# A change to a kernel

A Trainium2 kernel in raw Bass. Each change is traced through the code before it is run; then its result is given, and at the end why.

## The inputs

The reference program's inputs, by name, type and shape:

~~~text
x: float32 [6250, 256]
src: int32 [100000]
dst: int32 [100000]
edge_attr_256: float32 [100000, 256]
edge_attr_64: float32 [100000, 64]
edge_weight: float32 [100000]
L0_gnn_W: float32 [256, 256]
L0_gnn_att_src: float32 [4, 64]
L0_gnn_att_dst: float32 [4, 64]
L0_gnn_bias: float32 [256]
L0_gnn_prelu_a: float32 [1]
L1_gnn_W1: float32 [256, 256]
L1_gnn_b1: float32 [256]
L1_gnn_W2: float32 [256, 256]
L1_gnn_b2: float32 [256]
L1_gnn_gamma: float32 [256]
L1_gnn_beta: float32 [256]
L2_gnn_W: float32 [256, 256]
L2_gnn_b: float32 [256]
L3_gnn_Wq: float32 [256, 256]
L3_gnn_bq: float32 [256]
L3_gnn_Wk: float32 [256, 256]
L3_gnn_bk: float32 [256]
L3_gnn_Wv: float32 [256, 256]
L3_gnn_bv: float32 [256]
L3_gnn_We: float32 [64, 32]
L3_gnn_be: float32 [32]
L3_gnn_Wo: float32 [256, 256]
L3_gnn_bo: float32 [256]
L3_gnn_ln1_g: float32 [256]
L3_gnn_ln1_b: float32 [256]
L3_gnn_ln2_g: float32 [256]
L3_gnn_ln2_b: float32 [256]
L3_gnn_W1: float32 [256, 1024]
L3_gnn_b1: float32 [1024]
L3_gnn_W2: float32 [1024, 256]
L3_gnn_b2: float32 [256]
L3_gnn_alpha: float32 [1]
L3_gnn_beta: float32 [1]
~~~

## The kernel

This version passes the check below. Parts that the changes do not touch are left out, as marked.

~~~python
import numpy as np
from contextlib import ExitStack, contextmanager
import concourse.bass as bass
from concourse import mybir
F32 = mybir.dt.float32
I32 = mybir.dt.int32
BF16 = mybir.dt.bfloat16
ALU = mybir.AluOpType
ACT = mybir.ActivationFunctionType
AX = mybir.AxisListType
P = 128
N = 6250
E = 100000
D = 256
# ... lines 15 to 21 left out
STEPS = -(-(EDGE_TILES + NODE_TILES - 1) // (GROUP * RING)) * GROUP * RING
# ... lines 23 to 31 left out
BIG = 1.0e30
# ... lines 33 to 36 left out
    def sem(name):
        held.append(nc.alloc_semaphore(name=name))
        return held[-1]
# ... lines 40 to 44 left out
    def __init__(self, eng, sem, base=0):
        self.eng, self.sem, self.base, self.n = eng, sem, base, 0
    def tick(self, ins):
        ins.then_inc(self.sem, 1)
        self.n += 1
        return ins
# ... lines 51 to 95 left out
    def sb(name, shape, dt=F32):
        return ctx.enter_context(nc.sbuf_tensor(name, shape, dt))
    def dram(name, shape, dt=F32):
        return nc.dram_tensor(name, shape, dt, kind="Internal").ap()
    k.lane = sb("lane", [P, 1])
    k.iota = sb("iota", [P, P])
    k.ident = sb("ident", [P, P])
# ... lines 103 to 112 left out
    k.psum = ctx.enter_context(nc.psum_tensor("psum", [P, 8, 512], F32))
# ... lines 114 to 152 left out
def transpose_pair(pe, psum_bank, rows, ident, halves=2):
# ... lines 154 to 158 left out
def prepare(nc, k, src, dst, weight, gcn_bias, x, w, att_src, att_dst, bias):
    with ExitStack() as ctx:
        def sb(name, shape, dt=F32):
            return ctx.enter_context(nc.sbuf_tensor(name, shape, dt))
        sem = ctx.enter_context(semaphores(nc))
# ... lines 164 to 195 left out
        link = sb("p_link", [1, 4, STEPS])
# ... lines 197 to 251 left out
        def _(pool):
# ... lines 253 to 265 left out
            pool.dma_start(k.rows_link.rearrange("(o a) s -> o a s", o=1), link[:]).then_inc(tables_stored, 16)
# ... lines 267 to 275 left out
        def _(act):
            act.dma_start(bias_row[:], gcn_bias.partition_broadcast(P)).then_inc(bias_landed, 16)
            act.wait_ge(bias_landed, 16)
            for half in k.gcn[1].rearrange("(h t p) d -> h p t d", h=2, p=P):
                act.dma_start(half, bias_row[:].unsqueeze(1).to_broadcast([P, NT // 2, D])).then_inc(table_out, 16)
            act.wait_ge(zeroed, 1)
            for table in k.gcn[2:]:
                for half in table.rearrange("(h t p) d -> h p t d", h=2, p=P):
                    act.dma_start(half, zero[:].unsqueeze(1).to_broadcast([P, NT // 2, D])).then_inc(table_out, 16)
# ... lines 285 to 293 left out
        def _(dve):
# ... lines 295 to 323 left out
            ch.tick(dve.tensor_scalar(k.anti[:], k.iota[:], k.lane[:, 0:1], float(P - 1), ALU.add, ALU.is_equal))
# ... lines 325 to 336 left out
            ch.then(dve.tensor_tensor(last[:], ps[0:NODE_TILES, 0, 0:1], k.lane[0:NODE_TILES, :], ALU.add))
# ... lines 338 to 362 left out
            ch.tick(dve.tensor_scalar(k.first_gap[:], k.dloc[:], 0.0, -BIG, ALU.is_lt, ALU.mult))
            ch.then(dve.tensor_scalar(k.last_gap[:], k.dloc[:], float(P - 1), -BIG, ALU.is_gt, ALU.mult))
# ... lines 365 to 387 left out
            ch.tick(dve.tensor_scalar(flat(mask[:]), flat(dlocbuf[:]), 0.0, -BIG, ALU.is_lt, ALU.mult))
            ch.then(dve.tensor_scalar(flat(above[:]), flat(dlocbuf[:]), float(P - 1), -BIG, ALU.is_gt, ALU.mult))
# ... lines 390 to 393 left out
            ch.then(dve.tensor_scalar(stop[:, :, 1:P], stop[:, :, 1:P], -BIG, None, ALU.mult))
            dve.sem_inc(stop_ready, 1)
            ch.wait()
            ch.tick(dve.tensor_scalar(k.first_gap[:], k.first_gap[:], -BIG, None, ALU.mult))
            ch.tick(dve.tensor_scalar(k.last_gap[:], k.last_gap[:], -BIG, None, ALU.mult))
            ch.then(dve.tensor_tensor(joint[:, 1:STEPS], ends[:, 0, 1:STEPS], ends[:, 1, 0:STEPS - 1], ALU.not_equal))
            ch.then(dve.tensor_scalar(joint[:, 1:STEPS], joint[:, 1:STEPS], -BIG, None, ALU.mult))
            ch.then(dve.tensor_tensor(ends[:, 0, :], ends[:, 0, :], ends[:, 1, :], ALU.not_equal))
            ch.then(dve.tensor_scalar(ends[:, 0, :], ends[:, 0, :], -BIG, None, ALU.mult))
            ch.tick(dve.tensor_tensor(link[:, 0, :], ends[:, 0, :], joint[:, 0:STEPS], ALU.min))
            ch.tick(dve.tensor_tensor(link[:, 1, :], ends[:, 0, ::-1], joint[:, STEPS:0:-1], ALU.min))
            ch.tick(dve.tensor_copy(link[:, 2, :], joint[:, 0:STEPS]))
            ch.then(dve.tensor_copy(link[:, 3, :], joint[:, STEPS:0:-1]))
# ... lines 407 to 424 left out
        def _(pe):
# ... lines 426 to 469 left out
            for it in passes(pe, NODE_PASSES):
                for b in range(PAIRS):
# ... lines 472 to 474 left out
                    transpose_pair(pe, k.psum[:, TURN_BANK + b % BANKS], xin[b], k.ident[:]).then_inc(turned, 1)
# ... lines 476 to 484 left out
def gat_edges(nc, k):
    H = 4
    SB = P // H
# ... lines 488 to 490 left out
    W = D + 2 * H + 1
    T = SB + 1
    NADD = SB + 2
    SETUP = 5
    with ExitStack() as ctx:
        def sb(name, shape, dt=F32):
            return ctx.enter_context(nc.sbuf_tensor(name, shape, dt))
        sem = ctx.enter_context(semaphores(nc))
        idx = [sb(f"e0_idx{u}", [P, SB], I32) for u in range(2)]
        rows = [sb(f"e0_rows{u}", [P, SB, W]) for u in range(2)]
# ... lines 501 to 504 left out
        join = [sb(f"e0_join{u}", [1, 2, H, T]) for u in range(2)]
        gap = [sb(f"e0_gap{u}", [1, 2, H, SB]) for u in range(2)]
        far = [sb(f"e0_far{u}", [1, 2, H, T]) for u in range(2)]
        logit = sb("e0_logit", [P, H, SB])
        local = sb("e0_local", [P, P])
        links = sb("e0_links", [1, 2, H, SB])
        step_down = sb("e0_step_down", [1, H])
# ... lines 512 to 515 left out
        scale = sb("e0_scale", [P, H])
# ... lines 517 to 521 left out
        (spread_ready, looked_up, logit_ready, turned, local_ready, ends_ready, links_ready, step_ready, shrink_ready,
         back_ready, arg_ready, weight_ready, weighed, half_weighed, onehot_ready, summed, added, chain, cleared, half_cleared) = (
             sem(f"e0_{n}") for n in (
                 "spread_ready", "looked_up", "logit_ready", "turned", "local_ready", "ends_ready", "links_ready",
                 "step_ready", "shrink_ready", "back_ready", "arg_ready", "weight_ready", "weighed", "half_weighed", "onehot_ready",
                 "summed", "added", "chain", "cleared", "half_cleared"))
# ... lines 528 to 531 left out
        def _(sp):
            sp.wait_ge(cleared, SETUP)
            for it in ends_apart(sp, ROUNDS):
                for u in range(2):
# ... lines 536 to 540 left out
                    for a in range(2):
                        at = n * SB if a == 0 else (STEPS - SB) - n * SB
                        for to, row, lo in ((join, a, 1), (gap, 2 + a, 0)):
                            sp.dma_start(to[u][0:1, a, :, lo:lo + SB],
                                         k.rows_link[row:row + 1, bass.ds(at, SB)].unsqueeze(1)
                                         .to_broadcast([1, H, SB])).then_inc(tables_landed[u], 16)
# ... lines 547 to 566 left out
        def _(act):
            for u in range(2):
                act.copy(idx[u][:], k.src_idx[:, u * SB:(u + 1) * SB]).then_inc(idx_ready, 1)
            def weigh(n, u, q):
                for s in range(q * GROUP, (q + 1) * GROUP):
                    for h in range(H // 2, H):
                        at = slice(h * (D // H), (h + 1) * (D // H))
                        ins = act.activation(rows[u][:, s, at], rows[u][:, s, at], ACT.Copy,
                                             scale=rows[u][:, s, D + h:D + h + 1])
                ins.then_inc(half_weighed, 1)
            for it in ends_apart(act, ROUNDS):
                for u in range(2):
                    n = it * 2 + u
                    start = isinstance(it, int) and it == 0 and u == 0
                    for q in range(GB):
                        if not start:
                            if q == 0:
                                act.wait_ge(weight_ready, 2 * n)
# ... lines 585 to 588 left out
                        if q == 5:
                            act.wait_ge(step_ready, n + 1)
                            act.activation(shrink[:], step_down[:], ACT.Exp).then_inc(shrink_ready, 1)
                    act.wait_ge(arg_ready, n + 1)
                    act.activation(k.psum[:, WEIGHT, 0:P], logit[:].rearrange("p h s -> p (h s)"), ACT.Exp
                                   ).then_inc(weight_ready, 1)
                    act.activation(by_step(rows[u][:, :, D:D + H]), logit[:], ACT.Exp).then_inc(weight_ready, 1)
            act.wait_ge(weight_ready, 2 * BLOCKS)
# ... lines 597 to 599 left out
        def _(pe):
# ... lines 601 to 613 left out
            def add_up(n, u, q):
# ... lines 615 to 617 left out
                for s in range(GROUP):
                    pe.wait_ge(added, n * NADD + q * GROUP + s + (3 if q else 1))
                    pe.matmul(k.psum[:, s, 0:W], onehot[q % 2][:, s, :], rows[u][:, q * GROUP + s, :],
# ... lines 621 to 625 left out
            for it in ends_apart(pe, ROUNDS):
                for u in range(2):
# ... lines 628 to 630 left out
                    for q in range(GB):
                        if not start:
                            add_up(n - 1, 1 - u, q)
                        if q == 3:
                            pe.wait_ge(logit_ready, n + 1)
                            pe.transpose(k.psum[:, TURN, 0:P], logit[:].rearrange("p h s -> p (h s)"), k.ident[:]
                                         ).then_inc(turned, 1)
                        if q == 4:
                            pe.wait_ge(local_ready, n + 1)
                            pe.matmul(k.psum[0:1, TURN, P:2 * P], local[:, P - 1:P], k.ident[:], start=True, stop=True)
                            pe.matmul(k.psum[0:1, TURN, 2 * P:3 * P], local[:, 0:1], k.anti[:], start=True, stop=True
                                      ).then_inc(ends_ready, 1)
                            pe.transpose(k.psum[:, BACK, 0:P], local[:], k.ident[:])
# ... lines 644 to 658 left out
        def _(dve):
            OPS = 13
            dve.sem_inc(spread_ready, RING)
            dve.sem_inc(added, GROUP)
# ... lines 663 to 665 left out
            for u in range(2):
                setup.tick(dve.memset(join[u][:], -BIG))
                setup.tick(dve.memset(far[u][:], -BIG))
            setup.wait()
            assert setup.n == SETUP
            dve.wait_ge(half_cleared, 1)
            def spread_group(n, u, q):
# ... lines 673 to 675 left out
                if q == 0:
                    dve.tensor_scalar(first[u][:], drow[0][:, 0:1], k.lane[:, 0:1], None, ALU.is_equal)
                dve.tensor_scalar(spread[q % 2][:], drow[q % RING][:], k.lane[:, 0:1], None, ALU.is_equal
# ... lines 679 to 684 left out
            def weigh(n, u, q):
                if q == 0:
                    dve.wait_ge(weight_ready, 2 * n + 2)
# ... lines 688 to 690 left out
                dve.tensor_tensor(half, half, w.unsqueeze(3).to_broadcast([P, GROUP, H // 2, D // H]), ALU.mult
                                  ).then_inc(weighed, 1)
            def rescale(n, j):
                at = k.acc[:, bass.ds(j, 1), :].rearrange("p o w -> p (o w)")
                dve.wait_ge(added, n * NADD + GROUP)
                dve.tensor_tensor(at[:, 0:D].rearrange("p (h c) -> p h c", h=H),
                                  at[:, 0:D].rearrange("p (h c) -> p h c", h=H),
                                  scale[:].unsqueeze(2).to_broadcast([P, H, D // H]), ALU.mult).then_inc(added, 1)
                dve.tensor_tensor(at[:, D:D + H], at[:, D:D + H], scale[:], ALU.mult).then_inc(added, 1)
            def add_group(n, q, js):
                for s in range(GROUP):
                    st = q * GROUP + s
                    dve.wait_ge(summed, n * SB + st + 1 + 2 * SB)
                    dve.wait_ge(added, n * NADD + 2 + st + GROUP)
                    at = k.acc[:, bass.ds(js[st % 16], 1), :].rearrange("p o w -> p (o w)")
                    dve.tensor_tensor(at, at, k.psum[:, s, 0:W], ALU.add).then_inc(added, 1)
# ... lines 707 to 716 left out
            def local_max(n, it, u, ch):
                dve.wait_ge(turned, n + 1)
                dve.wait_ge(tables_landed[u], (it + 1) * (16 * (H + 4)))
                ch.then(dve.tensor_tensor_scan(local[:], stop[u][:, 0:P], k.psum[:, TURN, 0:P], -BIG,
                                               ALU.add, ALU.max))
                dve.tensor_tensor_scan(local[:, ::-1], stop[u][:, P:0:-1], local[:, ::-1], -BIG, ALU.add, ALU.max
                                       ).then_inc(local_ready, 1)
            def link_steps(n, u, ch):
                dve.wait_ge(ends_ready, n + 1)
                ends = k.psum[0:1, TURN, P:3 * P].rearrange("o (a h s) -> o a h s", a=2, h=H)
                ch.tick(dve.tensor_copy(far[u][:, 0, :, 0], far[1 - u][:, 0, :, SB]))
                ch.then(dve.tensor_copy(far[u][:, :, :, 1:T], ends))
                ch.then(dve.tensor_tensor_scan(far[u][:].rearrange("o a h s -> o (a h s)"),
                                               join[u][:].rearrange("o a h s -> o (a h s)"),
                                               far[u][:].rearrange("o a h s -> o (a h s)"), -BIG, ALU.add, ALU.max))
                dve.tensor_tensor(links[:], far[u][:, :, :, 0:SB], gap[u][:], ALU.add).then_inc(links_ready, 1)
                ch.then(dve.tensor_tensor(step_down[:], far[u][:, 0, :, 0], far[u][:, 1, ::-1, SB], ALU.subtract))
                dve.tensor_scalar(step_down[:], step_down[:], 0.0, None, ALU.min).then_inc(step_ready, 1)
            def find_top(n, u, ch):
                dve.wait_ge(back_ready, n + 1)
                steps = bass.ds(n * SB, SB)
                wide = lambda t: t[:, steps].unsqueeze(1).to_broadcast([P, H, SB])
                per_head = lambda t: t.rearrange("p (h s) -> p h s", h=H)
                ch.tick(dve.tensor_tensor(reach[:, 0], per_head(k.psum[:, BACK, P:2 * P]), wide(k.first_gap), ALU.add))
                ch.tick(dve.tensor_scalar(scale[:], k.psum[:, BACK, 3 * P:3 * P + H], -1.0, first[u][:, 0:1],
# ... lines 742 to 747 left out
                dve.tensor_copy(rows[u][:, :, D + 2 * H:W], k.is_last[:, steps].unsqueeze(2))
            for q in range(GB):
                spread_group(0, 0, q)
            for it in ends_apart(dve, ROUNDS):
                for u in range(2):
# ... lines 753 to 756 left out
                    for q in range(GB):
# ... lines 758 to 777 left out
                        if q == 7:
                            dve.tensor_tensor(logit[:], logit[:], top[:], ALU.subtract).then_inc(arg_ready, 1)
                            ch.then(dve.tensor_scalar(scale[:], scale[:], 1.0, None, ALU.add))
# ... lines 781 to 798 left out
def one_hot(dve, k, out, g):
    return dve.tensor_tensor(out[:], k.iota[:].unsqueeze(1).to_broadcast([P, GROUP, P]),
                             k.dloc[:, bass.ds(g * GROUP, GROUP)].unsqueeze(2).to_broadcast([P, GROUP, P]),
# ... lines 802 to 804 left out
def over_tiles(row, width=D):
    return row.unsqueeze(1).to_broadcast([P, 2, width])
# ... lines 807 to 823 left out
    ch.then(dve.scalar_tensor_tensor(out=shift[:], in0=mean_var[:, :, 0], scalar=-1.0, in1=std[:],
                                     op0=ALU.mult, op1=ALU.mult))
def norm_rows(act, out, value, std, shift):
    for t in range(2):
        ins = act.activation(out[:, t, :], value[:, t, :], ACT.Identity, bias=shift[:, t:t + 1], scale=std[:, t:t + 1])
    return ins
def gat_finish(nc, k, x, slope):
    H = 4
    with ExitStack() as ctx:
        def sb(name, shape, dt=F32):
            return ctx.enter_context(nc.sbuf_tensor(name, shape, dt))
        sem = ctx.enter_context(semaphores(nc))
# ... lines 836 to 859 left out
        def per_head(table, m):
            return table[:, bass.ds(2 * m, 2), :].unsqueeze(3).to_broadcast([P, 2, H, D // H])
# ... lines 862 to 877 left out
        def _(act):
            act.wait_ge(diff_ready, 1)
            act.activation(scaled[:], scaled[:], ACT.Exp)
            act.activation(own[:], own[:], ACT.Exp).then_inc(exps_ready, 1)
            act.wait_ge(coef_ready, 1)
            def weigh_own(it, b):
                m = it * PAIRS + b
                act.wait_ge(loads[b], (it + 1) * 32)
                for t in range(2):
                    for h in range(H):
                        at = slice(h * (D // H), (h + 1) * (D // H))
                        ins = act.activation(hin[b][:, t, at], hin[b][:, t, at], ACT.Copy,
                                             scale=own[:, bass.ds(2 * m + t, 1), h])
# ... lines 891 to 894 left out
            def norm(it, b):
                m = it * PAIRS + b
                act.wait_ge(scale_ready, m + 1)
                for t in range(2):
                    ins = act.activation(k.acc[:, bass.ds(2 * m + t, 1), 0:D].rearrange("p o d -> p (o d)"),
                                         y[b][:, t, :], ACT.Identity, bias=shift[b][:, t:t + 1],
                                         scale=std[b][:, t:t + 1])
# ... lines 902 to 904 left out
        def _(dve):
# ... lines 906 to 910 left out
            flag = k.acc[:, :, D + 2 * H:D + 2 * H + 1].to_broadcast([P, NT, H])
# ... lines 912 to 914 left out
            ch.then(dve.tensor_scalar(den[:], flag, -1.0, BIG, ALU.add, ALU.mult))
# ... lines 916 to 928 left out
            def weigh_sums(it, b):
# ... lines 930 to 932 left out
                for t in range(2):
                    a = scaled[:, bass.ds(2 * m + t, 1), :].rearrange("p o h -> p (o h)")
                    ch.tick(dve.tensor_tensor(
                        y[b][:, t].rearrange("p (h c) -> p h c", h=H),
                        k.acc[:, bass.ds(2 * m + t, 1), 0:D].rearrange("p o (h c) -> p (o h) c", h=H),
                        a.unsqueeze(2).to_broadcast([P, H, D // H]), ALU.mult))
# ... lines 939 to 952 left out
            def scale(it, b):
# ... lines 954 to 959 left out
            staged([(1, weigh_sums), (2, scale), (1, combine)])(dve)
def gin_edges(nc, k, src_cols, edge_attr):
# ... lines 962 to 968 left out
    with ExitStack() as ctx:
        def sb(name, shape, dt=F32):
            return ctx.enter_context(nc.sbuf_tensor(name, shape, dt))
        sem = ctx.enter_context(semaphores(nc))
# ... lines 973 to 982 left out
        src_landed, slots_ready, slot_chain, idx_ready, passed, moved, added, msg_ready = (
            sem(f"g_{n}") for n in ("src_landed", "slots_ready", "slot_chain", "idx_ready", "passed", "moved", "added",
# ... lines 985 to 996 left out
        class Group:
            def __init__(self, r, h, q):
# ... lines 999 to 1003 left out
                self.live = not isinstance(r, int) or self.g < GROUPS
# ... lines 1005 to 1035 left out
        def _(act):
# ... lines 1037 to 1039 left out
            def move_group(at):
                act.wait_ge(attr_landed[at.q % BATCH], (at.r * 2 + at.q // BATCH + 1) * 16)
                act.wait_ge(added, at.g + 1)
                act.copy(flat(k.psum[:, 4 + 2 * (at.q % 2):6 + 2 * (at.q % 2), :]), flat(attr[at.q % BATCH][:])
                         ).then_inc(moved, 1)
            def relu_group(at):
                act.wait_ge(added, at.g + 1 + 2)
# ... lines 1047 to 1056 left out
            for r, h in walk(act):
                for q in range(ROUND):
                    if not Group(r, h, q).live:
# ... lines 1060 to 1068 left out
        def _(dve):
            dve.sem_inc(added, 2)
# ... lines 1071 to 1081 left out
            ch.then(dve.tensor_scalar(by_group(base_at), by_group(k.step_j)[:, :, 0:1].to_broadcast([1, GROUPS, GROUP]),
# ... lines 1083 to 1089 left out
            def add_group(at):
                dve.wait_ge(gathered[at.q], (at.r + 1) * (16 * GROUP))
                dve.wait_ge(moved, at.g + 1)
                dve.tensor_tensor(tiles_of(at), flat(k.psum[:, 4 + 2 * (at.q % 2):6 + 2 * (at.q % 2), :]),
                                  tiles_of(at), ALU.add).then_inc(added, 1)
            def sum_group(at, j):
                dve.wait_ge(summed, at.g + 1 + 2)
                dve.wait_ge(stepped, at.g + 2)
                to = k.acc[:, bass.ds(j, GROUP), :]
                dve.tensor_tensor(to, to, parts[:, at.q % 2 * GROUP:at.q % 2 * GROUP + GROUP, :], ALU.add
# ... lines 1100 to 1102 left out
            for r, h in walk(dve):
                for q in range(ROUND):
                    if not Group(r, h, q).live:
                        continue
                    if Group(r, h, q + 1).live:
# ... lines 1108 to 1114 left out
        def _(pe):
            pe.sem_inc(summed, 2)
            pe.wait_ge(slots_ready, 2)
            for r, h in walk(pe):
                for q in range(ROUND):
                    at = Group(r, h, q)
                    if not at.live:
                        continue
                    if q % 2 == 0:
                        m = load_indices(nc, pe, slot_at, at.g * GROUP, 2 * GROUP, RING_TILES - 1)
                        to = load_indices(nc, pe, part_at, at.g * GROUP, 2 * GROUP, 2 * GROUP - 1)
# ... lines 1126 to 1132 left out
                    for s in range(GROUP):
                        st = q % 2 * GROUP + s
                        pe.matmul(parts[:, bass.ds(to[st], 1), :].rearrange("p o d -> p (o d)"), onehot[q % 2][:, s, :],
# ... lines 1136 to 1139 left out
def turn_pair(pe, bank, rows, ident):
    for h in range(2):
        for t in range(2):
            at = (h * 2 + t) * P
            ins = pe.transpose(bank[:, at:at + P], rows[:, t, h * P:(h + 1) * P], ident)
    return ins
def gin_nodes(nc, k, w1, b1, w2, b2, gamma, beta, w_next):
    with ExitStack() as ctx:
        def sb(name, shape, dt=F32):
            return ctx.enter_context(nc.sbuf_tensor(name, shape, dt))
        sem = ctx.enter_context(semaphores(nc))
# ... lines 1151 to 1240 left out
        def _(pe):
# ... lines 1242 to 1248 left out
            def turn_z(it, b):
                m = it * PAIRS + b
                pe.wait_ge(z_copied, m + 1)
                turn_pair(pe, k.psum[:, Z_BANK], k.acc[:, 2 * m:2 * m + 2, 0:D], k.ident[:]).then_inc(z_turned, 1)
# ... lines 1253 to 1267 left out
            def turn_out(it, b):
# ... lines 1269 to 1271 left out
                turn_pair(pe, k.psum[:, OUT_BANK], out[b], k.ident[:]).then_inc(out_turned, 1)
# ... lines 1273 to 1316 left out
def gcn_edges(nc, k, edge_feat, we):
    with ExitStack() as ctx:
        def sb(name, shape, dt=F32):
            return ctx.enter_context(nc.sbuf_tensor(name, shape, dt))
        sem = ctx.enter_context(semaphores(nc))
        away = sb("c_away", [P, STEPS])
        earlier = sb("c_earlier", [P, P])
# ... lines 1324 to 1327 left out
        before = [sb(f"c_before{b}", [P, GROUP]) for b in range(2)]
# ... lines 1329 to 1331 left out
        update = [sb(f"c_update{q}", [P, GROUP, D]) for q in range(RING)]
# ... lines 1333 to 1375 left out
        def _(dve):
# ... lines 1377 to 1380 left out
            ch.then(dve.tensor_scalar(earlier[:], k.iota[:], k.lane[:, 0:1], None, ALU.is_lt))
            ch.then(dve.tensor_scalar(away[:], away[:], k.lane[:, 0:1], None, ALU.add))
# ... lines 1383 to 1485 left out
def gcn_nodes(nc, k, gamma, beta, wq, wk, wv, bqkv):
    with ExitStack() as ctx:
        def sb(name, shape, dt=F32):
            return ctx.enter_context(nc.sbuf_tensor(name, shape, dt))
        sem = ctx.enter_context(semaphores(nc))
# ... lines 1491 to 1575 left out
        def _(pe):
# ... lines 1577 to 1589 left out
            def turn_xn(it, b):
# ... lines 1591 to 1593 left out
                turn_pair(pe, k.psum[:, b % BANKS], xn[b], k.ident[:]).then_inc(turned, 1)
# ... lines 1595 to 1665 left out
def att_edges(nc, k):
    H = 8
    DH = D // H
    SB = P // H
# ... lines 1670 to 1673 left out
    HOLD = BUFS * GB
    SLOT = 2 * D + H
    W = D + H
    T = SB + 1
    NADD = SB + 2
    LEAD = 4
# ... lines 1680 to 1686 stand in the diff
        sem = ctx.enter_context(semaphores(nc))
        idx = [sb(f"s3_idx{u}", [P, SB], I32) for u in range(BUFS)]
        rows = [sb(f"s3_rows{u}", [P, SB, SLOT]) for u in range(BUFS)]
        drow = [sb(f"s3_drow{q}", [P, GROUP * P], BF16) for q in range(GB)]
        edge_rows = [sb(f"s3_edge_rows{q}", [P, GROUP * DH]) for q in range(GB)]
        spread = [sb(f"s3_spread{b}", [P, GROUP * P]) for b in range(2)]
        apart = sb("s3_apart", [P, GROUP, P], BF16)
        onehot = [sb(f"s3_onehot{b}", [P, GROUP, P]) for b in range(2)]
        one, minus_lane = sb("s3_one", [P, 1]), sb("s3_minus_lane", [P, 1])
        off = sb("s3_off", [P, GROUP * P], BF16)
        logit = [sb(f"s3_logit{u}", [P, H, SB]) for u in range(BUFS)]
        first = [sb(f"s3_first{u}", [P, 1]) for u in range(BUFS)]
        stop = sb("s3_stop", [P, P + 1])
        local = sb("s3_local", [P, P + 2])
# ... lines 1701 to 1706 stand in the diff
        step_down, scale = sb("s3_step_down", [P, H]), sb("s3_scale", [P, H])
        gathered = [sem(f"s3_gathered{q}") for q in range(HOLD)]
        drow_landed = [sem(f"s3_drow_landed{q}") for q in range(GB)]
        rows_landed = [sem(f"s3_rows_landed{q}") for q in range(GB)]
        (tables_landed, cleared, idx_ready, passed, spread_ready, rows_moved, ep_added, looked_up, dotted,
         reduced, logit_ready, turned, scanned, local_ready, ends_ready, far_chain, far_ready, back_ready, topped,
         arg_ready, weight_ready, pool_weighed, act_weighed, off_ready, apart_ready, onehot_ready, summed, added) = (
             sem(f"s3_{n}") for n in (
                 "tables_landed", "cleared", "idx_ready", "passed", "spread_ready", "rows_moved", "ep_added",
                 "looked_up", "dotted", "reduced", "logit_ready", "turned", "scanned", "local_ready", "ends_ready",
                 "far_chain", "far_ready", "back_ready", "topped", "arg_ready", "weight_ready", "pool_weighed",
                 "act_weighed", "off_ready", "apart_ready", "onehot_ready", "summed", "added"))
        block = ctx.enter_context(nc.Block())
# ... lines 1720 to 1726 stand in the diff
            with long_loop(eng, 0, (BLOCKS - 4) // BUFS) as it:
                for c in range(BUFS):
                    yield Block(it, c)
            for n in range(BLOCKS - 2, BLOCKS + 2):
                yield n
# ... lines 1732 to 1734 left out
        class Group:
            def __init__(self, n, q, by=0):
# ... lines 1737 to 1739 left out
                if isinstance(n, int):
                    n += shift
                    self.n, self.u, self.turn = n, n % BUFS, n // BUFS
                    self.live = 0 <= n < BLOCKS
                else:
                    c = n.c + 2 + shift
                    self.n, self.u, self.turn = n.it * BUFS + c, c % BUFS, n.it + c // BUFS
                    self.live = True
# ... lines 1748 to 1754 left out
        def _(sp):
            sp.wait_ge(cleared, SETUP)
# ... lines 1757 to 1764 left out
            def load_tables(at):
                wait_if_any(sp, back_ready, at.n)
                sp.dma_start(stop[:], k.rows_stop[bass.ds(at.n * SB, SB), :].unsqueeze(0)
                             .to_broadcast([H, SB, P + 1])).then_inc(tables_landed, 16)
                for a in range(2):
                    begin = at.n * SB if a == 0 else (STEPS - SB) - at.n * SB
                    for to, row, lo in ((join, a, 1), (gap, 2 + a, 0)):
                        sp.dma_start(to[a:a + 1, :, lo:lo + SB],
                                     k.rows_link[row:row + 1, bass.ds(begin, SB)].unsqueeze(1)
                                     .to_broadcast([1, H, SB])).then_inc(tables_landed, 16)
# ... lines 1775 to 1777 left out
            for n in periods(sp):
                for q in range(GB):
                    ahead = Group(n, q, GB)
                    if ahead.live:
                        load_dst(ahead)
                        load_rows(ahead)
                    if q == 2 and Group(n, q).live:
                        load_tables(Group(n, 0))
        @block.gpsimd
        def _(pool):
# ... lines 1788 to 1797 left out
            def weigh(at):
                pool.wait_ge(weight_ready, 2 * at.n + 2)
                mine = rows[at.u][:, at.steps, D:D + ON_POOL * DH].rearrange("p s (h c) -> p s h c", h=ON_POOL)
                w = rows[at.u][:, at.steps, 2 * D:2 * D + ON_POOL]
                pool.tensor_tensor(mine, mine, w.unsqueeze(3).to_broadcast([P, GROUP, ON_POOL, DH]), ALU.mult
# ... lines 1803 to 1805 left out
            for n in periods(pool):
                for q in range(GB):
                    if Group(n, q, LEAD).live:
                        gather(Group(n, q, LEAD))
                    if Group(n, q, -WEIGH).live:
                        weigh(Group(n, q, -WEIGH))
        @block.scalar
        def _(act):
            act.wait_ge(cleared, SETUP)
            for u in range(2):
                act.copy(idx[u][:], k.src_idx[:, u * SB:(u + 1) * SB]).then_inc(idx_ready, 1)
            def spread_group(at):
# ... lines 1818 to 1822 left out
                if at.q == 0:
                    act.activation(first[at.u][:], off[:, 0:1], ACT.Relu, bias=one[:, 0:1], scale=-1.0)
                act.activation(spread[at.b][:], off[:], ACT.Relu, bias=one[:, 0:1], scale=-1.0
                               ).then_inc(spread_ready, 1)
            def move_rows(at):
                act.wait_ge(rows_landed[at.q], (at.n + 1) * 16)
                wait_if_any(act, ep_added, at.g)
                act.copy(k.psum[:, EP, 0:GROUP * DH], edge_rows[at.q][:]).then_inc(rows_moved, 1)
            def part(at):
                wait_if_any(act, onehot_ready, at.g)
                for s in range(GROUP):
                    ins = act.activation(apart[:, s, :], k.iota[:], ACT.Abs,
                                         bias=k.dloc[:, bass.ds(at.g * GROUP + s, 1)], scale=-1.0)
                ins.then_inc(apart_ready, 1)
            def mark(at):
                wait_if_any(act, summed, (at.g - 1) * GROUP)
                act.wait_ge(apart_ready, at.g + 1)
                act.activation(flat(onehot[at.b][:]), flat(apart[:]), ACT.Relu, bias=one[:, 0:1], scale=-1.0
                               ).then_inc(onehot_ready, 1)
            def weigh(at):
                act.wait_ge(weight_ready, 2 * at.n + 2)
                for s in range(at.q * GROUP, (at.q + 1) * GROUP):
                    for h in range(ON_POOL, H):
                        mine = rows[at.u][:, s, D + h * DH:D + (h + 1) * DH]
                        ins = act.activation(mine, mine, ACT.Copy, scale=rows[at.u][:, s, 2 * D + h:2 * D + h + 1])
                ins.then_inc(act_weighed, 1)
            def expo(at):
                act.wait_ge(arg_ready, at.n + 1)
                act.activation(by_step(rows[at.u][:, :, 2 * D:SLOT]), logit[at.u][:], ACT.Exp
                               ).then_inc(weight_ready, 1)
                act.activation(scale[:], step_down[:], ACT.Exp).then_inc(weight_ready, 1)
            def next_index(at):
                wait_if_any(act, reduced, (at.n - 2) * GB)
                act.copy(idx[at.u][:], k.src_idx[:, bass.ds(at.n * SB, SB)]).then_inc(idx_ready, 1)
            for q in range(2):
                spread_group(Group(0, q))
            move_rows(Group(0, 0))
            for n in periods(act):
                for q in range(GB):
                    if Group(n, q, 2).live:
                        spread_group(Group(n, q, 2))
                    at = Group(n, q, -WEIGH)
                    if at.live:
                        part(at)
                    if q == 2 and block_before(n, 1).live:
                        expo(block_before(n, 1))
                    if at.live:
                        weigh(at)
                    if Group(n, q, 1).live:
                        move_rows(Group(n, q, 1))
                    if at.live:
                        mark(at)
                    if q == 2 and block_before(n, -2).live:
                        next_index(block_before(n, -2))
        @block.tensor
        def _(pe):
            pe.wait_ge(cleared, SETUP)
# ... lines 1880 to 1888 left out
            def add_up(at):
# ... lines 1890 to 1892 left out
                for s in range(GROUP):
                    if at.q == 0:
                        wait_if_any(pe, added, (at.n - 1) * NADD + 2 + (GB - 1) * GROUP + s + 1)
                    else:
                        pe.wait_ge(added, at.n * NADD + 2 + (at.q - 1) * GROUP + s + 1)
                    pe.matmul(k.psum[:, s, 0:W], onehot[at.b][:, s, :], rows[at.u][:, at.q * GROUP + s, D:SLOT],
                              start=True, stop=True).then_inc(summed, 1)
            def turn(at):
                pe.wait_ge(logit_ready, at.n + 1)
                pe.transpose(link[:, 0:P], logit[at.u][:].rearrange("p h s -> p (h s)"), k.ident[:]).then_inc(turned, 1)
# ... lines 1903 to 1910 stand in the diff
                wide = lambda t: t[:, steps].unsqueeze(1).to_broadcast([P, H, SB])
                per_head = lambda t: t.rearrange("p (h s) -> p h s", h=H)
                fwd, back = per_head(link[:, 2 * P:3 * P]), per_head(link[:, 3 * P:4 * P])
                pe.matmul(fwd, select[:, 0, :], far_gap[:, :, 0:SB], start=True, stop=False)
                pe.matmul(fwd, ident16[:], wide(k.first_gap), start=False, stop=True)
                pe.matmul(back, select[:, 1, :], far_gap[:, ::-1, SB - 1::-1], start=True, stop=False)
                pe.matmul(back, ident16[:], wide(k.last_gap), start=False, stop=True)
                pe.matmul(link[:, 0:H], select[:, 2, :], far_gap[:, :, 0], start=True, stop=False)
                pe.matmul(link[:, 0:H], select[:, 3, :], far_gap[:, ::-1, SB], start=False, stop=True
                          ).then_inc(back_ready, 1)
            look_up(Group(0, 0))
            for n in periods(pe):
                for q in range(GB):
                    done = block_before(n, 1)
                    if q == 0 and done.live:
                        ends(done)
                    if Group(n, q, 1).live:
                        look_up(Group(n, q, 1))
                    if Group(n, q, -SUM).live:
                        add_up(Group(n, q, -SUM))
                    if q == 0 and done.live:
                        hand_back(done)
                    if q == GB - 1 and Group(n, q).live:
                        turn(Group(n, q))
        @block.vector
        def _(dve):
            ch = Chain(dve, cleared)
            ch.tick(dve.memset(k.acc[:, 0:1, 0:D], 0.0))
            ch.tick(dve.memset(k.shared[:, :, D:W], 0.0))
            ch.tick(dve.memset(one[:], 1.0))
# ... lines 1941 to 1946 stand in the diff
            for a in range(4):
                ch.tick(dve.tensor_scalar(is_row[:, a:a + 1], k.lane[0:4, :], float(a), None, ALU.is_equal))
            ch.wait()
            ch.tick(dve.tensor_scalar(select[:, 2, :], k.iota[0:4, :], 0.0, is_row[:, 0:1], ALU.mult, ALU.add))
            ch.then(dve.tensor_scalar(select[:, 3, :], k.iota[0:4, :], 0.0, is_row[:, 1:2], ALU.mult, ALU.add))
            ch.tick(dve.tensor_scalar(select[:, 0, :], select[:, 2, :], is_row[:, 2:3], None, ALU.add))
            ch.then(dve.tensor_scalar(select[:, 1, :], select[:, 3, :], is_row[:, 3:4], None, ALU.add))
            ch.then(dve.tensor_scalar(select[:, 3, :], select[:, 3, :], -1.0, None, ALU.mult))
            assert ch.n == SETUP
            def keys(at):
                return rows[at.u][:, at.steps, 0:D]
            def add_features(at):
                dve.wait_ge(gathered[at.slot], (at.turn + 1) * (16 * GROUP))
                dve.wait_ge(rows_moved, at.g + 1)
                to = keys(at).rearrange("p s (h c) -> p s h c", h=H)
                ep = k.psum[:, EP, 0:GROUP * DH].rearrange("p (s c) -> p s c", s=GROUP)
                dve.tensor_tensor(to, to, ep.unsqueeze(2).to_broadcast([P, GROUP, H, DH]), ALU.add).then_inc(ep_added, 1)
# ... lines 1964 to 1972 left out
            def finish_logits(at):
                dve.wait_ge(reduced, at.g + 1)
                w = k.weight[:, bass.ds(at.n * SB, SB)].unsqueeze(1).to_broadcast([P, H, SB])
                dve.scalar_tensor_tensor(out=logit[at.u][:], in0=logit[at.u][:], scalar=float(DH) ** -0.5, in1=w,
                                         op0=ALU.mult, op1=ALU.mult).then_inc(logit_ready, 1)
            def scan_on(at):
                dve.wait_ge(turned, at.n + 1)
                dve.wait_ge(tables_landed, (at.n + 1) * (16 * TABLES))
                dve.tensor_tensor_scan(local[:, 1:P + 1], stop[:, 0:P], link[:, 0:P], -BIG, ALU.add, ALU.max
                                       ).then_inc(scanned, 1)
            def scan_back(at):
                dve.wait_ge(scanned, at.n + 1)
# ... lines 1985 to 2000 stand in the diff
                dve.tensor_reduce(top[:].rearrange("p h s -> p (h s)"),
                                  link[:, P:4 * P].rearrange("p (a f) -> p f a", a=3), AX.X, ALU.max
                                  ).then_inc(topped, 1)
                dve.tensor_scalar(step_down[:], link[:, 0:H], 0.0, first[at.u][:, 0:1], ALU.min, ALU.mult)
            def below_top(at):
                dve.wait_ge(topped, at.n + 1)
                dve.tensor_tensor(logit[at.u][:], logit[at.u][:], top[:], ALU.subtract).then_inc(arg_ready, 1)
            def sums_of(j):
                return k.acc[:, bass.ds(j, 1), :].rearrange("p o w -> p (o w)")
            def rescale(at, j):
# ... lines 2011 to 2020 stand in the diff
                st = at.q * GROUP + s
                dve.wait_ge(summed, at.g * GROUP + s + 1)
                dve.wait_ge(added, at.n * NADD + 2 + st)
                to = sums_of(j[s])
                dve.scalar_tensor_tensor(out=to, in0=to, scalar=k.keep[:, bass.ds(at.g * GROUP + s, 1)],
                                         in1=k.psum[:, s, 0:W], op0=ALU.mult, op1=ALU.add).then_inc(added, 1)
            for n in periods(dve):
                for q in range(GB):
                    at, done, sums = Group(n, q), block_before(n, 1), Group(n, q, -ADD)
                    j = None
                    if sums.live:
                        j = load_indices(nc, dve, k.step_j, sums.g * GROUP, GROUP, NODE_TILES - 1)
                    if at.live:
                        add_features(at)
                    if q == 0 and done.live:
                        scan_on(done)
                    if sums.live and sums.q == 0:
                        rescale(sums, j[0])
                    add_step(sums, 0, j)
                    if q == 0 and done.live:
# ... lines 2041 to 2048 stand in the diff
                    if q == 1 and done.live:
# ... lines 2050 to 2055 stand in the diff
                    if q == GB - 1 and at.live:
                        finish_logits(at)
                    if q == 0 and done.live:
                        link_steps(done)
                    add_step(sums, 3, j)
def att_nodes(nc, k, wo, w1, w2, b1, rows, mixes, out_dram):
    H = 8
    FF = 1024
    NF = FF // P
    with ExitStack() as ctx:
        def sb(name, shape, dt=F32):
            return ctx.enter_context(nc.sbuf_tensor(name, shape, dt))
        sem = ctx.enter_context(semaphores(nc))
# ... lines 2069 to 2113 left out
        def _(pool):
            pool.wait_ge(share_ready, 1)
            def average(it, b):
                m = it * PAIRS + b
                pool.wait_ge(avg_turned, m + 1)
                for t in range(2):
                    w = share[:, bass.ds(2 * m + t, 1), :].rearrange("p o h -> p (o h)")
                    ins = pool.tensor_tensor(
                        avg[b % 3][:, t].rearrange("p (h c) -> p h c", h=H),
                        k.acc[:, bass.ds(2 * m + t, 1), 0:D].rearrange("p o (h c) -> p (o h) c", h=H),
                        w.unsqueeze(2).to_broadcast([P, H, D // H]), ALU.mult)
# ... lines 2125 to 2160 left out
        def _(pe):
# ... lines 2162 to 2186 left out
            def turn_avg(it, b):
# ... lines 2188 to 2190 left out
                turn_pair(pe, k.psum[:, AVG_BANK], avg[b % 3], k.ident[:]).then_inc(avg_turned, 1)
# ... lines 2192 to 2201 left out
            def turn_xn(it, b):
# ... lines 2203 to 2205 left out
                turn_pair(pe, k.psum[:, XN_BANK], y[b], k.ident[:]).then_inc(xn_turned, 1)
# ... lines 2207 to 2262 left out
def build(nc, a, out):
    with ExitStack() as ctx:
# ... lines 2265 to 2267 left out
        with scope("acc", [P, NT, D + 9]) as k.acc:
            with scope("is_last", [P, STEPS]) as k.is_last, scope("anti", [P, P]) as k.anti:
# ... lines 2270 to 2290 left out
def layout(i):
# ... lines 2292 to 2295 left out
    def column(name):
        return np.ascontiguousarray(i[name].reshape(-1, P).T)
    return {
        "x": padded(i["x"], NP, 0), "src": index("src", 0), "dst": index("dst", DST_PAD),
        "src_cols": np.ascontiguousarray(index("src", 0)[:TILE_COLS].T),
        "weight": index("edge_weight", 0), "edge_attr": padded(i["edge_attr_256"], EA_TILES * P, 0),
        "edge_feat": np.ascontiguousarray(padded(i["edge_attr_64"], EA_TILES * P, 0).T),
# ... lines 2303 to 2326 left out
~~~

## The check

Each version is built for the chip and then run in the instruction-level simulator with its race detector on. The run must end, and the outputs must be finite and agree with the reference within bounds. A version can fail by a data race, a semaphore race, a deadlock, NaN or inf, wrong values, a read of memory that it has not written, or a refusal by the build. The simulator fills memory that was never written with NaN and refuses most reads of bytes that still belong to an earlier tile. The race detector takes semaphore waits and drains, with what follows from them, as order. Queue order serves between TensorE's matmuls and transposes, except in the row-tile case below; on another engine it does not order a compute instruction's write after an earlier compute instruction's read, whatever the distance. It also counts as data races, when nothing orders them, two engines on one PSUM bank and 32-partition quadrant, reads included; two matmuls from different row tiles of one tiling mode into one bank and quadrant; and two Pool instructions in which different Q7 cores both read or both write the same 16 partitions, the cores being counted from each operand's start partition. A wait on an engine's compute instruction covers its earlier compute instructions. Most reads of SBUF or PSUM bytes last written under another tensor's name are refused, padding included.

## Change 1, to the kernel above

~~~diff
--- before.py
+++ after.py
@@ -1680,7 +1680,7 @@
     WEIGH, SUM, ADD = 6, 7, 8
     ON_POOL = 5
     LOOK, EP, LINK = 4, 6, 7
-    SETUP = 18
+    SETUP = 19
     with ExitStack() as ctx:
         def sb(name, shape, dt=F32):
             return ctx.enter_context(nc.sbuf_tensor(name, shape, dt))
@@ -1701,6 +1701,7 @@
         join, far_gap = sb("s3_join", [2, H, T]), sb("s3_far_gap", [4, H, T])
         far, gap = far_gap[0:2], far_gap[2:4]
         select = sb("s3_select", [4, 4, P])
+        limit = sb("s3_limit", [2, 1])
         is_row = sb("s3_is_row", [4, 4])
         anti, ident16 = sb("s3_anti", [P, P]), sb("s3_ident16", [P, P], BF16)
         top = sb("s3_top", [P, H, SB])
@@ -1720,7 +1721,10 @@
         dloc_rows = k.rows_dloc.rearrange("(o s) l -> o (s l)", o=1)
         by_step = lambda t: t.rearrange("p s h -> p h s")
         link = k.psum[:, LINK, :]
+        ends_in = link[0:2, 2 * P:2 * P + H * T].rearrange("a (h s) -> a h s", h=H)
+        scale_in = link[:, 2 * P:2 * P + H]
         TABLES = 5
+        scale_moved = sem("s3_scale_moved")
         def periods(eng):
             for n in (0, 1):
                 yield n
@@ -1903,8 +1907,8 @@
             def ends(at):
                 pe.wait_ge(local_ready, at.n + 1)
                 pe.transpose(link[:, P:2 * P], local[:, 1:P + 1], k.ident[:])
-                pe.matmul(link[0:2, 3 * P:4 * P], local[:, P:P + 2], k.ident[:], start=True, stop=False)
-                pe.matmul(link[0:2, 3 * P:4 * P], local[:, 0:2], anti[:], start=False, stop=True).then_inc(ends_ready, 1)
+                pe.matmul(link[0:2, 0:P], local[:, P:P + 2], k.ident[:], start=True, stop=False)
+                pe.matmul(link[0:2, 0:P], local[:, 0:2], anti[:], start=False, stop=True).then_inc(ends_ready, 1)
             def hand_back(at):
                 pe.wait_ge(far_ready, at.n + 1)
                 steps = bass.ds(at.n * SB, SB)
@@ -1941,6 +1945,7 @@
             ch.tick(dve.tensor_scalar(minus_lane[:], k.lane[:], -1.0, None, ALU.mult))
             ch.tick(dve.memset(join[:], -BIG))
             ch.tick(dve.memset(far_gap[:], -BIG))
+            ch.tick(dve.tensor_scalar(limit[:], k.lane[0:2, :], -2.0 * BIG, BIG, ALU.mult, ALU.add))
             ch.tick(dve.memset(local[:], 0.0))
             ch.tick(dve.tensor_scalar(anti[:], k.iota[:], k.lane[:, 0:1], float(P - 1), ALU.add, ALU.is_equal))
             ch.tick(dve.tensor_copy(ident16[:], k.ident[:]))
@@ -1985,16 +1990,15 @@
                 dve.tensor_tensor_scan(local[:, P:0:-1], stop[:, P:0:-1], local[:, P:0:-1], -BIG, ALU.add, ALU.max
                                        ).then_inc(local_ready, 1)
             def carry_on(at):
-                dve.tensor_copy(far[0:1, :, 0], far[0:1, :, SB]).then_inc(far_chain, 1)
+                dve.wait_ge(ends_ready, at.n + 1)
+                dve.tensor_scalar(ends_in[:, :, 0], far[:, :, SB], limit[:, 0:1], None, ALU.min).then_inc(far_chain, 1)
             def take_ends(at):
-                dve.wait_ge(ends_ready, at.n + 1)
-                dve.wait_ge(far_chain, 2 * at.n + 1)
-                dve.tensor_copy(far[:, :, 1:T], link[0:2, 3 * P:4 * P].rearrange("a (h s) -> a h s", h=H)
+                dve.tensor_copy(ends_in[:, :, 1:T], link[0:2, 0:P].rearrange("a (h s) -> a h s", h=H)
                                 ).then_inc(far_chain, 1)
             def link_steps(at):
                 dve.wait_ge(far_chain, 2 * at.n + 2)
                 dve.tensor_tensor_scan(far[:].rearrange("a h s -> a (h s)"), join[:].rearrange("a h s -> a (h s)"),
-                                       far[:].rearrange("a h s -> a (h s)"), -BIG, ALU.add, ALU.max
+                                       ends_in.rearrange("a h s -> a (h s)"), -BIG, ALU.add, ALU.max
                                        ).then_inc(far_ready, 1)
             def find_top(at):
                 dve.wait_ge(back_ready, at.n + 1)
@@ -2011,10 +2015,12 @@
                 to = sums_of(j)
                 dve.wait_ge(weight_ready, 2 * at.n + 2)
                 wait_if_any(dve, added, at.n * NADD)
+                dve.tensor_copy(scale_in, scale[:]).then_inc(scale_moved, 1)
+                dve.wait_ge(scale_moved, at.n + 1)
                 dve.tensor_tensor(to[:, 0:D].rearrange("p (h c) -> p h c", h=H),
                                   to[:, 0:D].rearrange("p (h c) -> p h c", h=H),
-                                  scale[:].unsqueeze(2).to_broadcast([P, H, DH]), ALU.mult).then_inc(added, 1)
-                dve.tensor_tensor(to[:, D:W], to[:, D:W], scale[:], ALU.mult).then_inc(added, 1)
+                                  scale_in.unsqueeze(2).to_broadcast([P, H, DH]), ALU.mult).then_inc(added, 1)
+                dve.tensor_tensor(to[:, D:W], to[:, D:W], scale_in, ALU.mult).then_inc(added, 1)
             def add_step(at, s, j):
                 if not at.live:
                     return
@@ -2041,8 +2047,6 @@
                         scan_back(done)
                     if at.live:
                         times_query(at)
-                    if q == 0 and done.live:
-                        carry_on(done)
                     add_step(sums, 1, j)
                     if at.live:
                         reduce_heads(at)
@@ -2050,6 +2054,7 @@
                         find_top(done)
                     add_step(sums, 2, j)
                     if q == 0 and done.live:
+                        carry_on(done)
                         take_ends(done)
                     if q == 1 and done.live:
                         below_top(done)
~~~

### Trace

1. The diff, hunk by hunk.
- `SETUP` goes from 18 to 19. New SBUF tensor `limit` [2, 1].
- Two views of bank 7 (`link`): `ends_in` on partitions 0:2, columns 256 to 392 (H*T = 8*17 = 136), and `scale_in` on all partitions, columns 256 to 264. New semaphore `scale_moved`.
- `ends` writes its [2, 128] result to columns 0:128 instead of 384:512.
- Setup gains a ticked `tensor_scalar` that fills `limit`.
- `carry_on` and `take_ends` write `ends_in`. The `ends_ready` wait moves into `carry_on`, and the wait for `far_chain` 2n+1 goes. `link_steps` reads `ends_in` and writes `far`.
- `rescale` copies `scale` to `scale_in`, waits, and multiplies by `scale_in`.
- The call of `carry_on` moves from after `times_query` to just before `take_ends`.

2. Setup. One `ch.tick` is added and `SETUP` rises by one, so `assert ch.n == SETUP` still balances. `limit` has lane 0 -> BIG = 1e30 and lane 1 -> -2e30 + 1e30 = -1e30, both finite in fp32. Does anything order its write before the read in `carry_on`? The later `ch.wait()` and `ch.then` calls on `select` wait on the chain after it. Closed.

3. Operand rules. `carry_on` takes `far` and `limit` from SBUF and outputs fp32 to PSUM. `take_ends` has one PSUM input and a PSUM output. `link_steps` has `join` in SBUF and `ends_in` in PSUM. In `rescale`, `to` is in SBUF and `scale_in` in PSUM. The Trainium skill's PSUM page allows VectorE one PSUM tensor input and 4-byte writes; each instruction keeps to that. All start at partition 0, and column 392 is below 512. The new tensor `limit` itself has 4 bytes per partition.

4. Values of the carry. Previously row 0 of `far[..., 0]` took `far[..., SB]`, and row 1 stayed at -BIG. Now row 0 is min(far, 1e30) = far. For row 1, `far[1, :, SB]` is at least a finite end value, so the min with -1e30 gives -1e30. In block 0 `far` is -BIG from the memset, and both rows give -BIG. In the scan, column 0 of each head has `join` = -BIG, and prev - 1e30 rounds to -1e30 for ordinary logits, so both rows come out as before. `take_ends` fills s = 1..16 and `carry_on` s = 0: all 136 columns are written before the scan.

5. Do the matmuls at columns 0:128 destroy something needed? Those columns hold the transposed logits, whose one printed reader is `scan_on`. `ends` waits `local_ready` at n+1, set by `scan_back`, which waits `scanned`. The columns are free. The first matmul has start=True, so it overwrites partitions 0:2; the second accumulates on the same columns with no start between. `hand_back` later writes `link[:, 0:H]` with start=True. The sum is correct.

6. Bank 7, PE against DVE, in period n with done = n-1. PE: `turn(n-1)` in the previous q = 3, `ends(n-1)` behind `local_ready`, `hand_back(n-1)` behind `far_ready`, then `turn(n)` behind `logit_ready`. DVE: `scan_on` waits `turned`, and `rescale` follows it. The increment of `local_ready` comes from the later `scan_back`, and a wait on it covers the DVE instructions before it. So `rescale` lies between `turn` and `ends`. `carry_on` waits `ends_ready`; `take_ends` and `link_steps` follow, and only `far_ready` releases `hand_back`. `find_top` waits `back_ready`, and `turn(n)` waits for `finish_logits`, which is later. No overlap on the bank.

7. The ends of the loop. ADD = 8 and GB = 16/4 = 4, so `rescale` of block n-2 runs in period n at q = 0. Period 2: block 0 is rescaled and done is 1, as in step 6. A middle period, 10: block 8 and done 9. Period BLOCKS+1: block BLOCKS-1 is rescaled while done = BLOCKS is not live, so `scan_on` is absent. Could PE still be on bank 7? Its last writes are `hand_back(BLOCKS-1)` in period BLOCKS, and `find_top` waited `back_ready` there. It is not.

8. DVE writes after its own reads, which queue order does not order.
- `scale_in` written after `find_top(n-2)` read columns 128:512: `below_top` waits `topped`.
- `scale_in` written after the previous `rescale` read it: `wait_if_any(dve, added, at.n * NADD)` stands before the copy, and NADD = 18 counts all of that block's additions. For block 0 there is no earlier reader.
- `carry_on` and `take_ends` share columns 256:264 on partitions 0:2 with `scale_in`. `rescale` read them in this same period. Between them stands `add_step(sums, 0, j)`, which waits `added` at n*NADD+2, reached only after both multiplies. For period 2 that value is 2. When sums is not live, there was no `rescale`.
- `link_steps` writes `far` after `carry_on` read it: the wait for `far_chain` 2n+2 needs both increments of this block.

9. The removed wait for 2n+1. It kept `take_ends` from overwriting `far[..., SB]` before the old copy read it. `take_ends` no longer writes `far`, and its outputs are disjoint from those of `carry_on`. `take_ends` still reads PE data after `ends_ready`, waited one instruction earlier on the same queue.

10. Reads of fresh data. Multiplies after the copy: `scale_moved` at at.n+1, one increment per block (block 0 waits 1, block 8 waits 9). `carry_on` reads `far` written by the previous `link_steps`: `far_ready`, then `hand_back`, then `back_ready`, waited in `find_top`. The `join` data is covered by the `tables_landed` wait in `scan_on`.

11. `scale` itself. ACT overwrites it in `expo(n-1)` at q = 2 behind `arg_ready`, whose increment follows the copy on DVE. The copy waited `weight_ready` at 2n+2 for its own block. Two multiplies still raise `added` by 2, so NADD holds.

12. Could moving the `ends_ready` wait lock? `take_ends` already waited there. PE issues `ends` first at q = 0 and needs only `local_ready`, which DVE gives before `add_step` 1. No cycle.

13. `scale_moved` is allocated after `nc.Block()` is entered, by the same `sem` helper, so it is in `held`. The helper's exit lines are left out. Only DVE increments it and waits on it.

14. Weighing. No fault was found. The riskiest new access is the overlap of `scale_in` and `ends_in` at columns 256:264, closed by `dve.wait_ge(added, at.n * NADD + 2 + st)` in `add_step`. Next is DVE on bank 7 in `rescale`, closed by the `turned` wait before it and `local_ready` after it. The forecast is a pass.

Verdict before the run: it passes the check (chance of passing: 88 in 100).

### Result

The version passed the check. It also gave the right result on a Trainium2 chip.

## Why change 1 passed

A near version failed with a data race:

~~~text
PsumBankConflict: PSUM bank conflict (core 0): DVE WRITE(psum) and the earlier Activation WRITE(psum) both use PSUM bank 6, partitions 0-31, and nothing orders them: the earlier instruction is Activation instruction #3555 and engine DVE is only synchronized with Activation instructions through #3552.
Prior Instruction I-23524 : ACT TensorCopy wait:S[s3_ep_added]>=5 out=[dt.float32@psum_set+3072:[[4096, 128], [1, 128]]] in=[dt.float32@s3_edge_rows1_set:[[128, 128], [1, 128]]]  update:S[s3_rows_moved]++1
Current Instruction I-26809 : DVE TensorCopy out=[dt.float32@psum_set+3328:[[4096, 1], [17, 8]]] in=[dt.float32@s3_far_gap_set+16:[[136, 1], [17, 8]]]  update:S[s3_far_chain]++1
~~~

From that version to this one (the hunks that bear on the fault; 3 others are left out):

~~~diff
--- before.py
+++ after.py
@@ -1721,7 +1722,8 @@
         by_step = lambda t: t.rearrange("p s h -> p h s")
         link = k.psum[:, LINK, :]
-        scale = k.psum[:, EP, P:P + H]
-        ends_in = k.psum[0:2, EP, 2 * P:2 * P + H * T].rearrange("a (h s) -> a h s", h=H)
+        ends_in = link[0:2, 2 * P:2 * P + H * T].rearrange("a (h s) -> a h s", h=H)
+        scale_in = link[:, 2 * P:2 * P + H]
         TABLES = 5
+        scale_moved = sem("s3_scale_moved")
         def periods(eng):
             for n in (0, 1):
@@ -1853,5 +1855,5 @@
                 act.activation(by_step(rows[at.u][:, :, 2 * D:SLOT]), logit[at.u][:], ACT.Exp
                                ).then_inc(weight_ready, 1)
-                act.activation(scale, step_down[:], ACT.Exp).then_inc(weight_ready, 1)
+                act.activation(scale[:], step_down[:], ACT.Exp).then_inc(weight_ready, 1)
             def next_index(at):
                 wait_if_any(act, reduced, (at.n - 2) * GB)
@@ -1989,9 +1991,8 @@
                                        ).then_inc(local_ready, 1)
             def carry_on(at):
-                dve.tensor_copy(ends_in[0:1, :, 0], far[0:1, :, SB]).then_inc(far_chain, 1)
+                dve.wait_ge(ends_ready, at.n + 1)
+                dve.tensor_scalar(ends_in[:, :, 0], far[:, :, SB], limit[:, 0:1], None, ALU.min).then_inc(far_chain, 1)
             def take_ends(at):
-                dve.wait_ge(ends_ready, at.n + 1)
-                dve.wait_ge(far_chain, 2 * at.n + 1)
-                dve.tensor_copy(ends_in[:, :, 1:T], link[0:2, 3 * P:4 * P].rearrange("a (h s) -> a h s", h=H)
+                dve.tensor_copy(ends_in[:, :, 1:T], link[0:2, 0:P].rearrange("a (h s) -> a h s", h=H)
                                 ).then_inc(far_chain, 1)
             def link_steps(at):
@@ -2015,8 +2016,10 @@
                 dve.wait_ge(weight_ready, 2 * at.n + 2)
                 wait_if_any(dve, added, at.n * NADD)
+                dve.tensor_copy(scale_in, scale[:]).then_inc(scale_moved, 1)
+                dve.wait_ge(scale_moved, at.n + 1)
                 dve.tensor_tensor(to[:, 0:D].rearrange("p (h c) -> p h c", h=H),
                                   to[:, 0:D].rearrange("p (h c) -> p h c", h=H),
-                                  scale.unsqueeze(2).to_broadcast([P, H, DH]), ALU.mult).then_inc(added, 1)
-                dve.tensor_tensor(to[:, D:W], to[:, D:W], scale, ALU.mult).then_inc(added, 1)
+                                  scale_in.unsqueeze(2).to_broadcast([P, H, DH]), ALU.mult).then_inc(added, 1)
+                dve.tensor_tensor(to[:, D:W], to[:, D:W], scale_in, ALU.mult).then_inc(added, 1)
             def add_step(at, s, j):
                 if not at.live:
@@ -2045,6 +2048,4 @@
                     if at.live:
                         times_query(at)
-                    if q == 0 and done.live:
-                        carry_on(done)
                     add_step(sums, 1, j)
                     if at.live:
@@ -2054,4 +2055,5 @@
                     add_step(sums, 2, j)
                     if q == 0 and done.live:
+                        carry_on(done)
                         take_ends(done)
                     if q == 1 and done.live:
~~~

The easiest break was the bank that holds the scan input. In the near version `ends_in` and `scale` lay in bank `EP` (6), which Activation fills in `move_rows`. The message names the pair. The ACT copy that waited `s3_ep_added` >= 5 is group 5's `move_rows`. The DVE copy with step 17 and count 8 is block 0's `carry_on`, writing `ends_in[0:1, :, 0]`. In period 1, q = 0, `add_features` of group 4 raises `ep_added` to 5 and frees that ACT write, and DVE then reached `carry_on` with no wait on `rows_moved` for it. The columns differ, but the skill's PSUM page and the message both count bank and quadrant.

Here both views are in `link`, bank 7. No printed Activation instruction of `att_edges` touches that bank: `expo` writes `scale[:]` in SBUF, and DVE copies it to `scale_in`. That leaves PE and DVE. `rescale` lies between the `turned` wait in `scan_on` and the `local_ready` that releases `ends`. `carry_on`, now next to `take_ends`, begins with `dve.wait_ge(ends_ready, at.n + 1)`, so PE has finished `ends`; `hand_back` waits for `far_ready`, which `link_steps` raises afterwards.

The trace in hindsight. Step 6 decided it: it places every DVE access to bank 7 between PE's `turn`, `ends` and `hand_back`. It speaks only of PE against DVE and leaves unsaid that Activation stays off the bank, the very fault of the near version; step 11 does treat `scale` as a buffer that ACT writes and DVE copies. Step 8 closes the reuse of columns 256:264 inside DVE: the wait is for `added` at 2 in block 0, and at 18n + 2 in general. Step 7's GB = 16/4 rests on left-out definitions, though the four `add_step` calls agree with it. Step 13's exit of the semaphore helper is left out too; the pass settles that doubt for this program, and the chip gave the right result.

To carry over. When a small operand moves into spare columns of a PSUM bank, list every engine that uses that bank and quadrant, not the columns, and find the wait that orders each access of one engine against those of the others.
